# A change to a kernel

A Trainium2 kernel in Tile for eight cores. Each change is traced through the code before it is run; then its result is given, and at the end why.

## The inputs

From the reference program:

~~~python
kernel_name = 'mk_prb_d1_jaxref_r8_953e90'
~~~

The reference program's inputs, by name, type and shape, before any split over the cores:

~~~text
L0_attn_x: bfloat16 [8, 512, 128]
L0_attn_Wq: bfloat16 [128, 128]
L0_attn_bq: bfloat16 [128]
L0_attn_Wk: bfloat16 [128, 128]
L0_attn_bk: bfloat16 [128]
L0_attn_Wv: bfloat16 [128, 128]
L0_attn_bv: bfloat16 [128]
L0_attn_Wpos: bfloat16 [128, 128]
L0_attn_Wf: bfloat16 [128, 128]
L0_attn_bf: bfloat16 [128]
L0_attn_u: bfloat16 [16, 8]
L0_attn_v: bfloat16 [16, 8]
L0_attn_gamma: bfloat16 [128]
L0_attn_beta: bfloat16 [128]
L0_ffn_W13: bfloat16 [8, 128, 688]
L0_ffn_W2: bfloat16 [8, 344, 128]
L0_ffn_Wr: bfloat16 [128, 8]
~~~

## The kernel

This version passes the check below.

~~~python
import math
import ml_dtypes
import numpy as np
from concourse import bass, mybir
BF = mybir.dt.bfloat16
F32 = mybir.dt.float32
A = mybir.AluOpType
AF = mybir.ActivationFunctionType
AX = mybir.AxisListType
S, D, H, HD, E, F = 512, 128, 16, 8, 8, 344
EPS = 1e-5
SCALE = 1.0 / math.sqrt(128.0)
LO, HI = 1e-26, 1e26
N1 = 2
def input_shard_spec():
    return {"L0_attn_x": (("core_a", "core_b", "hbm"), None, None)}
def _tables():
    w = 1.0 / 10000.0 ** (np.arange(0.0, D, 2.0) / D)
    w2 = np.concatenate([w, w])[:, None]
    m = np.arange(S)[None, :]
    c_tab = np.cos((S - 1 - m) * w2)
    s_tab = np.sin((S - 1 - m) * w2)
    def pe(pos):
        return np.concatenate([np.sin(pos * w[:, None]), np.cos(pos * w[:, None])], 0)
    sel = np.zeros((128, 4, 144))
    for s in range(4):
        for b in range(4):
            h = 4 * b + s
            for c in range(8):
                sel[32 * b + c, s, 8 * h + c] = 1
            sel[32 * b + 8, s, 128 + h] = 1
    keep = np.ones((128, 64))
    keep[127, 48:] = 0
    p = np.arange(128)[:, None]
    c = np.arange(128)[None, :]
    mask_u = (p >= c).astype(np.float32)
    slot = np.concatenate([((p // 8) % 4 == s) for s in range(4)] + [(p // 8 == h) for h in range(16)], 1)
    iota = np.tile(np.arange(8.0), (128, 4))
    parts = dict(
        ident=np.eye(128), slot=slot, iota=iota,
        c0=c_tab[:, :256], s0=s_tab[:, :256], c1=c_tab[:, 256:], s1=s_tab[:, 256:],
        pl=pe(m), pu=pe(m - S), mu=mask_u, keep=keep, sel=sel.reshape(128, -1),
    )
    off, at = {}, 0
    for k, v in parts.items():
        off[k] = (at, at + v.shape[1])
        at += v.shape[1]
    return np.concatenate(list(parts.values()), 1).astype(ml_dtypes.bfloat16), off
def kernel(tc, ins, outs):
    nc = tc.nc
    out = outs[0]
    g = {k.replace("L0_", "").replace("attn_", "").replace("ffn_", ""): v for k, v in ins.items()}
    consts, off = _tables()
    cd = nc.inline_tensor(consts, name="k_consts")
    early = off["c0"][0]
    with tc.sbuf_pool(name="sb", bufs=1) as sb, tc.sbuf_pool(name="wk", bufs=3) as wk, tc.sbuf_pool(
        name="ep", bufs=8
    ) as ep, tc.psum_pool(name="ps", bufs=1) as ps:
        def bank(tag, dt=F32, n=512):
            return ps.tile([128, n], dt, tag=tag, bufs=6 if tag == "sc" else 1, name=tag)
        dmy = sb.tile([128, 2], F32, name="dmy")
        nc.vector.memset(dmy[:], 1.0)
        nc.scalar.activation(out=dmy[:, 1:2], in_=dmy[:, 0:1], func=AF.Sqrt)
        rows = sb.tile([8, 128], BF, name="rows")
        nc.vector.memset(rows[:], 0.0)
        rows2 = sb.tile([2, 128], BF, name="rows2")
        ones = sb.tile([128, 512], BF, name="ones")
        nc.vector.memset(ones[:], 1.0)
        x = sb.tile([128, 4, 128], BF, name="x")
        nc.sync.dma_start(out=x[:], in_=g["x"][0, :, :].rearrange("(p t) d -> p t d", t=4))
        ct = sb.tile([128, consts.shape[1]], BF, name="ct")
        nc.scalar.dma_start(out=ct[:, 0:early], in_=cd[:, 0:early])
        wr = sb.tile([128, 8], BF, name="wr")
        wqkv = sb.tile([128, 3, 128], BF, name="wqkv")
        w13 = sb.tile([128, E, 2 * F], BF, name="w13")
        wpos = sb.tile([128, 128], BF, name="wpos")
        wpv = g["Wpos"].rearrange("(w two) c -> two w c", two=2)
        w2 = sb.tile([128, E, 3, 128], BF, name="w2")
        wf = sb.tile([128, 128], BF, name="wf")
        def row(t, i, n, eng):
            src = g[n]
            src = src[:, :].flatten() if len(src.shape) == 2 else src[:]
            eng.dma_start(out=t[i : i + 1, :], in_=src.rearrange("(a b) -> a b", a=1))
        nc.scalar.dma_start(out=wqkv[:, 0, :], in_=g["Wq"][:, :])
        for i, n in enumerate(("bq", "u", "v", "gamma", "beta")):
            row(rows, i, n, nc.sync)
        nc.scalar.dma_start(out=wr[:], in_=g["Wr"][:, :])
        nc.sync.dma_start(out=wpos[0:64, :], in_=wpv[0, :, :])
        nc.sync.dma_start(out=wpos[64:128, :], in_=wpv[1, :, :])
        nc.sync.dma_start(out=ct[:, early : off["pl"][0]], in_=cd[:, early : off["pl"][0]])
        nc.sync.dma_start(out=w13[:, 0:1, :], in_=g["W13"][0:1, :, :].rearrange("e p f -> p e f"))
        nc.sync.dma_start(out=wqkv[:, 1, :], in_=g["Wk"][:, :])
        nc.sync.dma_start(out=wqkv[:, 2, :], in_=g["Wv"][:, :])
        nc.sync.dma_start(out=w13[:, 1:N1, :], in_=g["W13"][1:N1, :, :].rearrange("e p f -> p e f"))
        for e0, e1 in ((0, N1), (N1, E)):
            for k in range(3):
                n = 128 if k < 2 else 88
                nc.sync.dma_start(
                    out=w2[0:n, e0:e1, k, :],
                    in_=g["W2"][e0:e1, 128 * k : 128 * k + n, :].rearrange("e p d -> p e d"),
                )
            if e0 == 0:
                nc.sync.dma_start(out=ct[:, off["pl"][0] :], in_=cd[:, off["pl"][0] :])
                for i, n in enumerate(("bv", "bf")):
                    row(rows2, i, n, nc.sync)
                nc.sync.dma_start(out=wf[:], in_=g["Wf"][:, :])
        nc.sync.dma_start(out=w13[:, N1:E, :], in_=g["W13"][N1:E, :, :].rearrange("e p f -> p e f"))
        def c_(k):
            return ct[:, off[k][0] : off[k][1]]
        ident = c_("ident")
        slot0 = off["slot"][0]
        pl, pu = c_("pl"), c_("pu")
        muu = c_("mu").bitcast(mybir.dt.uint16)
        va_ = sb.tile([128, 4, 16, 32], BF, name="vaug")
        nc.gpsimd.memset(va_[:], 0.0)
        nc.gpsimd.memset(va_[:, :, :, 8:9], 1.0)
        rp = sb.tile([128, 16, 513], BF, name="rp")
        nc.gpsimd.memset(rp[:, :, 512:513], 0.0)
        zT = sb.tile([128, 513], BF, name="zT")
        nc.gpsimd.memset(zT[:, 512:513], 0.0)
        st = sb.tile([128, 4, 6], F32, name="st")
        mv = sb.tile([128, 4, 2], F32, name="mv")
        for t in range(4):
            nc.vector.bn_stats(st[:, t, :], x[:, t, :])
        for t in range(4):
            nc.vector.bn_aggr(mv[:, t, :], st[:, t, :])
        va = sb.tile([128, 2, 4], F32, name="va")
        nc.vector.tensor_scalar(out=va[:, 0, :], in0=mv[:, :, 1], scalar1=EPS, scalar2=None, op0=A.add)
        nc.vector.tensor_scalar(
            out=va[:, 1, :], in0=mv[:, :, 1], scalar1=1.0 + EPS, scalar2=EPS * EPS, op0=A.mult, op1=A.add
        )
        rstd = sb.tile([128, 2, 4], F32, name="rstd")
        nc.scalar.activation(out=va[:], in_=va[:], func=AF.Sqrt)
        nc.scalar.activation(out=dmy[:, 1:2], in_=va[:, 0, 0:1], func=AF.Silu)
        nc.vector.reciprocal(rstd[:], va[:])
        xn = sb.tile([128, 4, 128], BF, name="xn")
        z = sb.tile([128, 4, 128], BF, name="z")
        for dst, i in ((z, 1), (xn, 0)):
            for t in range(4):
                nc.vector.tensor_scalar(
                    out=dst[:, t, :], in0=x[:, t, :], scalar1=mv[:, t, 0:1], scalar2=rstd[:, i, t : t + 1],
                    op0=A.subtract, op1=A.mult,
                )
        xT = sb.tile([128, 512], BF, name="xT")
        xnT = sb.tile([128, 512], BF, name="xnT")
        def transposed(src, tag):
            p = ps.tile([128, 512], BF, tag=tag, bufs=6 if tag == "sc" else 1, name="tp")
            for t in range(4):
                nc.tensor.transpose(p[:, 128 * t : 128 * t + 128], src[:, t, :], ident)
            return p
        lg = bank("ud")
        def p_logits():
            for t in range(4):
                nc.tensor.matmul(
                    lg[:, 8 * t : 8 * t + 8], lhsT=xT[:, 128 * t : 128 * t + 128], rhs=wr[:], start=True, stop=True
                )
            nc.tensor.matmul(lg[:, 32:40], lhsT=ones[:, 0:128], rhs=wr[:], start=True, stop=True)
        col = sb.tile([128, 8], F32, name="col")
        col2 = sb.tile([128, 2], F32, name="col2")
        betac = sb.tile([128, 1], BF, name="betac")
        wg = sb.tile([128, 3, 128], BF, name="wg")
        bias = sb.tile([128, 2], F32, name="bias")
        tmpb = sb.tile([128, 1], F32, name="tmpb")
        bvt = sb.tile([128, 1], BF, name="bvt")
        dg = sb.tile([128, 3, 128], BF, name="dg")
        wpt = sb.tile([128, 256], BF, name="wpt")
        wps = sb.tile([128, 16, 256], BF, name="wps")
        zb = sb.tile([128, 1], F32, name="zb")
        zb16 = sb.tile([128, 1], BF, name="zb16")
        kb16 = sb.tile([128, 1], BF, name="kb16")
        kb = sb.tile([128, 1], F32, name="kb")
        qu = sb.tile([128, 512], BF, name="qu")
        qv = sb.tile([128, 512], BF, name="qv")
        kmat = sb.tile([128, 512], BF, name="kmat")
        km = sb.tile([128, 4, 512], BF, name="km")
        qss = sb.tile([128, 512], F32, name="qss")
        sdg = sb.tile([128, 64], F32, name="sdg")
        vss = sb.tile([128, 512], BF, name="vss")
        z4 = zT[:, 0:512].rearrange("k (p t) -> k t p", t=4)
        z41 = zT[:, 1:513].rearrange("k (p t) -> k t p", t=4)
        def p_z():
            nc.scalar.activation(
                out=z4, in_=transposed(z, "sc")[:].rearrange("k (t p) -> k t p", t=4), func=AF.Identity, accum_out=zb[:]
            )
            nc.vector.tensor_scalar(out=zb16[:], in0=zb[:], scalar1=-1.0 / S, scalar2=None, op0=A.mult)
        def p_cols():
            cp = ps.tile([128, 8], BF, tag="sc", bufs=6, name="cp")
            nc.tensor.transpose(cp[:], rows[:], ident[0:8, 0:8])
            nc.vector.tensor_copy(out=col[:], in_=cp[:])
            nc.vector.tensor_copy(out=betac[:], in_=col[:, 4:5])
            nc.vector.tensor_scalar(out=wg[:, 0, :], in0=wqkv[:, 0, :], scalar1=col[:, 3:4], scalar2=None, op0=A.mult)
            bp = bank("sc")
            nc.tensor.matmul(bp[:, 0:1], lhsT=wqkv[:, 0, :], rhs=betac[:], start=True, stop=True)
            nc.vector.tensor_tensor(out=tmpb[:], in0=bp[:, 0:1], in1=col[:, 0:1], op=A.add)
            nc.vector.tensor_scalar(out=bias[:, 0:2], in0=col[:, 1:3], scalar1=tmpb[:], scalar2=None, op0=A.add)
        def p_cols2():
            cp = ps.tile([128, 2], BF, tag="sc", bufs=6, name="cp2")
            nc.tensor.transpose(cp[:], rows2[:], ident[0:2, 0:2])
            nc.vector.tensor_copy(out=col2[:], in_=cp[:])
            bp = bank("sc")
            nc.tensor.matmul(bp[:, 1:2], lhsT=wqkv[:, 2, :], rhs=betac[:], start=True, stop=True)
            nc.vector.tensor_tensor(out=bvt[:], in0=bp[:, 1:2], in1=col2[:, 0:1], op=A.add)
            nc.vector.tensor_scalar(out=dg[:, 1, :], in0=ident, scalar1=col2[:, 1:2], scalar2=None, op0=A.mult)
        def p_wpos():
            wp = ps.tile([128, 128], BF, tag="sc", bufs=6, name="wp")
            nc.tensor.transpose(wp[:], wpos[:], ident)
            nc.vector.tensor_copy(out=wpt[:, 0:128], in_=wp[:])
            nc.vector.tensor_scalar(out=wpt[:, 128:192], in0=wp[:, 64:128], scalar1=-1.0, scalar2=None, op0=A.mult)
            nc.vector.tensor_copy(out=wpt[:, 192:256], in_=wp[:, 0:64])
        def p_wps(h):
            nc.gpsimd.tensor_scalar(
                out=wps[:, h, :], in0=wpt[:], scalar1=ct[:, slot0 + 4 + h : slot0 + 5 + h], scalar2=0.0,
                op0=A.mult, op1=A.add,
            )
        def p_q():
            pr = bank("sc")
            nc.tensor.matmul(pr[:], lhsT=wg[:, 0, :], rhs=zT[:, 0:512], start=True, stop=True)
            nc.scalar.activation(out=qv[:], in_=pr[:], func=AF.Identity, bias=bias[:, 1:2])
            nc.scalar.activation(out=qu[:], in_=pr[:], func=AF.Identity, bias=bias[:, 0:1])
        def p_kb():
            nc.vector.tensor_scalar(out=wg[:, 1:3, :], in0=wqkv[:, 1:3, :], scalar1=col[:, 3:4], scalar2=None, op0=A.mult)
            kp = bank("ud")
            nc.tensor.matmul(kp[:, 0:1], lhsT=wg[:, 1, :], rhs=zb16[:], start=True, stop=True)
            nc.vector.tensor_copy(out=kb16[:], in_=kp[:, 0:1])
            nc.vector.tensor_copy(out=kb[:], in_=kb16[:])
        def p_k():
            pr = bank("sc")
            nc.tensor.matmul(pr[:], lhsT=wg[:, 1, :], rhs=zT[:, 0:512], start=True, stop=True)
            nc.scalar.activation(out=kmat[:], in_=pr[:], func=AF.Identity, bias=kb[:])
        def p_km(s):
            nc.gpsimd.tensor_scalar(
                out=km[:, s, :], in0=kmat[:], scalar1=ct[:, slot0 + s : slot0 + s + 1], scalar2=0.0,
                op0=A.mult, op1=A.add,
            )
        def p_v():
            vp = bank("sc")
            for t in range(4):
                nc.tensor.matmul(
                    vp[:, 128 * t : 128 * t + 128], lhsT=zT[:, 128 * t : 128 * t + 128], rhs=wg[:, 2, :],
                    start=True, stop=True,
                )
            nc.scalar.copy(va_[:, :, :, 0:8], vp[:].rearrange("p (t h d) -> p t h d", t=4, d=8))
        def p_sq():
            nc.vector.tensor_scalar(out=dg[:, 0, :], in0=ident, scalar1=bias[:, 0:1], scalar2=None, op0=A.mult)
            nc.vector.tensor_scalar(out=dg[:, 2, :], in0=ident, scalar1=kb[:], scalar2=None, op0=A.mult)
            qs = bank("rv")
            for t in range(4):
                o = qs[:, 128 * t : 128 * t + 128]
                nc.tensor.matmul(o, lhsT=z4[:, t, :], rhs=wg[:, 0, :], start=True, stop=False)
                nc.tensor.matmul(o, lhsT=ones[:, 0:128], rhs=dg[:, 0, :], start=False, stop=True)
            nc.vector.tensor_copy(out=qss[:], in_=qs[:])
        def p_sk():
            ks = bank("rv")
            for t in range(4):
                nc.tensor.matmul(
                    ks[:, 128 * t : 128 * t + 128], lhsT=z41[:, t, :], rhs=wg[:, 1, :], start=True, stop=False
                )
                nc.tensor.matmul(
                    ks[:, 128 * t : 128 * t + 128], lhsT=ones[:, 0:128], rhs=dg[:, 2, :], start=False, stop=True
                )
            nc.vector.tensor_tensor(out=qss[:], in0=ks[:], in1=qss[:], op=A.mult)
            nc.vector.tensor_reduce(
                out=sdg[:], in_=qss[:].rearrange("p (h d) -> p h d", d=8), axis=AX.X, op=A.add
            )
        def p_sv():
            vs = bank("sc")
            for t in range(4):
                nc.tensor.matmul(
                    vs[:, 128 * t : 128 * t + 128], lhsT=z41[:, t, :], rhs=wg[:, 2, :], start=True, stop=True
                )
            nc.vector.tensor_copy(out=vss[:], in_=vs[:])
        def rotate(h, eng):
            tt = wk.tile([128, 2, 2, 256], BF, name="tt")
            for i in range(2):
                r = bank("sc")
                for k in range(2):
                    nc.tensor.matmul(
                        r[:, 256 * k : 256 * k + 256],
                        lhsT=wps[:, h, 128 * k : 128 * k + 128],
                        rhs=qv[:, 256 * i : 256 * i + 256],
                        start=True,
                        stop=True,
                    )
                nc.vector.tensor_tensor(
                    out=tt[:, i].rearrange("p k c -> p (k c)"),
                    in0=r[:],
                    in1=ct[:, off["c0"][0] + 512 * i : off["c0"][0] + 512 * i + 512],
                    op=A.mult,
                )
            eng.tensor_tensor(
                out=rp[:, h, 0:512].rearrange("p (i c) -> p i c", i=2), in0=tt[:, :, 0, :], in1=tt[:, :, 1, :], op=A.add
            )
        xcs = {}
        def scaled(e, tag):
            cb = ps.tile([128, 2, 512], BF, tag=tag, bufs=6 if tag == "sc" else 1, name="cb")
            for k in range(2):
                for t in range(4):
                    nc.tensor.transpose(
                        cb[:, k, 128 * t : 128 * t + 128], cw[:, t, e + k : e + k + 1].to_broadcast([128, 128]), ident
                    )
            xc = sb.tile([128, 2, 512], BF, name=f"xc{e}")
            nc.vector.tensor_tensor(
                out=xc[:], in0=cb[:],
                in1=xnT[:].rearrange("p (a c) -> p a c", a=1).to_broadcast([128, 2, 512]), op=A.mult,
            )
            xcs[e], xcs[e + 1] = xc[:, 0, :], xc[:, 1, :]
        def hidden1(e, f, t0, nt):
            n = 128 if f < 2 else 88
            c0, c1 = 128 * t0, 128 * (t0 + nt)
            h1 = bank("sc")
            nc.tensor.matmul(
                h1[0:n, 0 : c1 - c0], lhsT=w13[:, e, 128 * f : 128 * f + n], rhs=xnT[:, c0:c1], start=True, stop=True
            )
            sl = wk.tile([128, 512], BF, name="sl", bufs=4)
            nc.scalar.activation(out=sl[0:n, 0 : c1 - c0], in_=h1[0:n, 0 : c1 - c0], func=AF.Silu)
            return sl
        def hidden3(e, f, t0, nt, sl, copy=False):
            n = 128 if f < 2 else 88
            c0, c1 = 128 * t0, 128 * (t0 + nt)
            cn = c1 - c0
            h3 = bank("sc")
            nc.tensor.matmul(
                h3[0:n, 0:cn], lhsT=w13[:, e, F + 128 * f : F + 128 * f + n], rhs=xcs[e][:, c0:c1],
                start=True, stop=True,
            )
            hh = wk.tile([128, 512], BF, name="hh", bufs=4)
            if copy:
                h3s = wk.tile([128, 512], BF, name="h3s")
                nc.scalar.copy(h3s[0:n, 0:cn], h3[0:n, 0:cn])
                h3 = h3s
            nc.vector.tensor_tensor(out=hh[0:n, 0:cn], in0=h3[0:n, 0:cn], in1=sl[0:n, 0:cn], op=A.mult)
            return hh
        def ffn(e0, e1, y, between, middle={}, depth=2, halves=0, start=0, upto=None, hs=None):
            todo = [(e, f, 0, 4) for e in range(e0, e1 - halves) for f in range(3)]
            for t0 in (0, 2) if halves else ():
                todo += [(e, f, t0, 2) for e in range(e1 - halves, e1) for f in range(3)]
            put = []
            for i, (e, f, t0, nt) in enumerate(todo):
                put += [(i, t) for t in range(t0, t0 + nt)]
            def where(t):
                return (y[t // 2], t % 2) if halves else (y, t)
            ends = {}
            for i, t in put:
                k = t // 2 if halves else 0
                ends.setdefault(k, [(i, t), None])[1] = (i, t)
            hs = {} if hs is None else hs
            for i in range(start, len(todo) + depth if upto is None else upto):
                if i < len(todo):
                    sl = hidden1(*todo[i])
                    for fn in middle.get(i, ()):
                        fn()
                    hs[i] = hidden3(*todo[i], sl, copy=i > 3 and i % 3 == 2 and todo[i][3] == 4)
                j = i - depth
                if j >= 0:
                    e, f, t0, nt = todo[j]
                    n = 128 if f < 2 else 88
                    hh = hs.pop(j)
                    for t in range(t0, t0 + nt):
                        yb_, k = where(t)
                        first, last = ends[t // 2 if halves else 0]
                        nc.tensor.matmul(
                            yb_[:, 128 * k : 128 * k + 128],
                            lhsT=hh[0:n, 128 * (t - t0) : 128 * (t - t0) + 128],
                            rhs=w2[0:n, e, f, :],
                            start=(j, t) == first,
                            stop=(j, t) == last,
                            skip_group_check=True,
                        )
                for fn in between.get(i, ()):
                    fn()
            return hs
        cw = sb.tile([128, 4, 8], BF, name="cw")
        def p_route():
            swr = sb.tile([128, 8], F32, name="swr")
            nc.vector.tensor_copy(out=swr[:], in_=lg[:, 32:40])
            ms = sb.tile([128, 4, 8], F32, name="ms")
            nc.vector.tensor_tensor(
                out=ms[:],
                in0=mv[:, :, 0:1].to_broadcast([128, 4, 8]),
                in1=swr[:].rearrange("p (a e) -> p a e", a=1).to_broadcast([128, 4, 8]),
                op=A.mult,
            )
            lc = sb.tile([128, 4, 8], F32, name="lc")
            nc.vector.tensor_tensor(
                out=lc[:], in0=lg[:, 0:32].rearrange("p (t e) -> p t e", t=4), in1=ms[:], op=A.subtract
            )
            mx = sb.tile([128, 4, 8], F32, name="mx")
            mi = sb.tile([128, 4, 8], mybir.dt.uint32, name="mi")
            for t in range(4):
                nc.vector.max(mx[:, t, :], lc[:, t, :])
            for t in range(4):
                nc.vector.max_index(mi[:, t, :], mx[:, t, :], lc[:, t, :])
            dl = sb.tile([128, 4], F32, name="dl")
            nc.vector.tensor_tensor(out=dl[:], in0=mx[:, :, 0], in1=mx[:, :, 1], op=A.subtract)
            nc.vector.tensor_tensor(out=dl[:], in0=dl[:], in1=rstd[:, 0, :], op=A.mult)
            th = sb.tile([128, 4], F32, name="th")
            nc.scalar.activation(out=th[:], in_=dl[:], func=AF.Tanh, scale=0.5)
            mif = sb.tile([128, 4, 2], F32, name="mif")
            nc.vector.tensor_copy(out=mif[:], in_=mi[:, :, 0:2])
            cwp = sb.tile([128, 2, 4, 8], F32, name="cwp")
            for k in range(2):
                nc.vector.tensor_tensor(
                    out=cwp[:, k],
                    in0=c_("iota").rearrange("p (t e) -> p t e", t=4),
                    in1=mif[:, :, k : k + 1].to_broadcast([128, 4, 8]),
                    op=A.is_equal,
                )
            w12 = sb.tile([128, 4, 2], F32, name="w12")
            nc.vector.tensor_scalar(out=w12[:, :, 0], in0=th[:], scalar1=0.5, scalar2=0.5, op0=A.mult, op1=A.add)
            nc.vector.tensor_scalar(out=w12[:, :, 1], in0=th[:], scalar1=-0.5, scalar2=0.5, op0=A.mult, op1=A.add)
            for k in range(2):
                nc.vector.tensor_tensor(
                    out=cwp[:, k], in0=cwp[:, k], in1=w12[:, :, k : k + 1].to_broadcast([128, 4, 8]), op=A.mult
                )
            nc.vector.tensor_tensor(out=cw[:], in0=cwp[:, 0], in1=cwp[:, 1], op=A.add)
        def rot_half(h, i, tt, tag):
            r = bank(tag)
            for k in range(2):
                nc.tensor.matmul(
                    r[:, 256 * k : 256 * k + 256],
                    lhsT=wps[:, h, 128 * k : 128 * k + 128],
                    rhs=qv[:, 256 * i : 256 * i + 256],
                    start=True,
                    stop=True,
                )
            nc.vector.tensor_tensor(
                out=tt[:, i].rearrange("p k c -> p (k c)"),
                in0=r[:],
                in1=ct[:, off["c0"][0] + 512 * i : off["c0"][0] + 512 * i + 512],
                op=A.mult,
            )
        avs, es = [], {}
        def values(s):
            av = bank("rv")
            for J in range(4):
                for B in range(4):
                    nc.tensor.matmul(
                        av[32 * B : 32 * B + 32, :],
                        lhsT=va_[:, J, 4 * B + s, :],
                        rhs=es[4 * s + J][:, B, :],
                        start=J == 0,
                        stop=J == 3,
                        tile_position=(0, 32 * B),
                        skip_group_check=True,
                    )
            a = sb.tile([128, 512], BF, name=f"avs{s}")
            (nc.scalar.copy if s == 3 else nc.vector.tensor_copy)(a[:], av[:])
            avs.append(a)
        def quad(n, fills):
            s, J = divmod(n, 4)
            scs = []
            ud = bank("ud")
            ee = ep.tile([128, 4, 512], BF, name="ee")
            es[n] = ee
            c0 = max(0, 128 * J - 1)
            c1 = 128 * J + 127
            lo = 1 if J == 0 else 0
            ks = slice(128 * J, 128 * J + 128)
            tt = wk.tile([128, 2, 2, 256], BF, name="tt") if s < 3 else None
            hr = 4 * J + s + 1
            place = {} if s == 3 else {-1: 0, 3: 1}
            if s in (1, 2) and J == 1:
                place = {0: 0, 3: 1}
            if -1 in place:
                rot_half(hr, 0, tt, "sc" if n == 0 else "rv")
            for B in range(4):
                nc.tensor.matmul(
                    ud[:, 128 * B + lo : 128 * B + 128], lhsT=pu[:, ks],
                    rhs=rp[:, 4 * B + s, 128 * J + lo : 128 * J + 128],
                    start=True, stop=True, skip_group_check=True,
                )
            for B in range(4):
                h = 4 * B + s
                sc = bank("sc")
                scs.append(sc)
                if J:
                    nc.tensor.matmul(
                        sc[:, 0:c0], lhsT=pu[:, ks], rhs=rp[:, h, 1 : 128 * J],
                        start=True, stop=False, skip_group_check=True,
                    )
                nc.tensor.matmul(
                    sc[:, c0:512], lhsT=pl[:, ks], rhs=rp[:, h, c0:512],
                    start=J == 0, stop=False, skip_group_check=True,
                )
                nc.vector.copy_predicated(sc[:, c0:c1], muu[:, lo:128], ud[:, 128 * B + lo : 128 * B + 128])
                if B in fills:
                    fills[B]()
                if B in place:
                    rot_half(hr, place[B], tt, "sc" if place[B] else "rv")
            if s < 3:
                (nc.vector if J == 3 else nc.gpsimd).tensor_tensor(
                    out=rp[:, hr, 0:512].rearrange("p (i c) -> p i c", i=2),
                    in0=tt[:, :, 0, :], in1=tt[:, :, 1, :], op=A.add,
                )
            if s and J == 0:
                values(s - 1)
            for B in range(4):
                nc.tensor.matmul(
                    scs[B][:],
                    lhsT=km[32 * B : 32 * B + 32, s, ks],
                    rhs=qu[32 * B : 32 * B + 32, :],
                    start=False,
                    stop=True,
                    tile_position=(32 * B, 0),
                    skip_group_check=True,
                )
            for B in range(4):
                nc.scalar.activation(out=ee[:, B, :], in_=scs[B][:], func=AF.Exp, scale=SCALE)
            for b in range(0, 4, 4 if n < 15 else 2):
                b1 = b + 4 if n < 15 else b + 2
                nc.gpsimd.affine_select(
                    out=ee[:, b:b1, c0:c1], in_=ee[:, b:b1, c0:c1], pattern=[[0, b1 - b], [-1, 128 - lo]],
                    compare_op=A.not_equal, fill=0.0, base=-lo, channel_multiplier=1,
                )
        w = sb.tile([128, 4, 16], BF, name="w")
        wv = sb.tile([128, 4, 144], BF, name="wv")
        def p_w():
            nc.scalar.activation(out=w[:].rearrange("p t h -> p (t h)"), in_=sdg[:], func=AF.Exp, scale=SCALE)
            nc.vector.tensor_tensor(
                out=wv[:, :, 128:144], in0=w[:], in1=c_("keep").rearrange("p (t h) -> p t h", t=4), op=A.mult
            )
            nc.vector.tensor_tensor(
                out=wv[:, :, 0:128].rearrange("p t (h d) -> p t h d", d=8),
                in0=vss[:].rearrange("p (t h d) -> p t h d", t=4, d=8),
                in1=wv[:, :, 128:144].rearrange("p t (h a) -> p t h a", a=1).to_broadcast([128, 4, 16, 8]),
                op=A.mult,
            )
        at = sb.tile([128, 4, 128], BF, name="at")
        aT = sb.tile([128, 512], BF, name="aT")
        ok = sb.tile([128, 4, 16], BF, name="ok")
        cnt = sb.tile([1, 1], F32, name="cnt")
        flag = sb.tile([1, 1], mybir.dt.int32, name="flag")
        yb = sb.tile([128, 512], F32, name="yb")
        mines = [sb.tile([128, 256], BF, name=f"mine{i}") for i in range(2)]
        everys = [sb.tile([128, 8, 256], BF, name=f"every{i}") for i in range(2)]
        def p_tk(i):
            tk = bank("rv")
            for k in range(2):
                t = 2 * i + k
                o = tk[:, 144 * k : 144 * k + 144]
                nc.tensor.matmul(o, lhsT=ident, rhs=wv[:, t, :], start=True, stop=False)
                for s in range(4):
                    nc.tensor.matmul(
                        o,
                        lhsT=avs[s][:].rearrange("k (p t) -> k t p", t=4)[:, t, :],
                        rhs=ct[:, off["sel"][0] + 144 * s : off["sel"][0] + 144 * s + 144],
                        start=False,
                        stop=s == 3,
                    )
            tkv = tk[:, 0:288].rearrange("p (t c) -> p t c", t=2)
            sums = tkv[:, :, 128:144]
            low = sb.tile([128, 2, 16], F32, name=f"low{i}")
            nc.vector.tensor_scalar(out=low[:], in0=sums, scalar1=LO, scalar2=None, op0=A.is_ge)
            nc.vector.scalar_tensor_tensor(
                out=ok[:, 2 * i : 2 * i + 2, :], in0=sums, scalar=HI, in1=low[:], op0=A.is_le, op1=A.mult
            )
            rc = sb.tile([128, 2, 16], F32, name=f"rc{i}")
            nc.vector.reciprocal(rc[:], tkv[:, :, 128:144])
            nc.vector.tensor_tensor(
                out=at[:, 2 * i : 2 * i + 2, :].rearrange("p t (h d) -> p t h d", d=8),
                in0=tkv[:, :, 0:128].rearrange("p t (h d) -> p t h d", d=8),
                in1=rc[:].rearrange("p t (h a) -> p t h a", a=1).to_broadcast([128, 2, 16, 8]),
                op=A.mult,
            )
        def p_flag():
            fp = bank("rv")
            nc.tensor.matmul(
                fp[0:1, 0:64], lhsT=ones[:, 0:1], rhs=ok[:].rearrange("p t h -> p (t h)"), start=True, stop=True
            )
            nc.vector.tensor_reduce(out=cnt[:], in_=fp[0:1, 0:64], axis=AX.X, op=A.min)
            nc.vector.tensor_scalar(out=flag[:], in0=cnt[:], scalar1=127.5, scalar2=None, op0=A.is_lt)
        def p_aT():
            nc.scalar.copy(aT[:], transposed(at, "rv")[:])
        def p_out():
            fo = bank("rv")
            for t in range(4):
                o = fo[:, 128 * t : 128 * t + 128]
                nc.tensor.matmul(o, lhsT=aT[:, 128 * t : 128 * t + 128], rhs=wf[:], start=True, stop=True)
            nc.vector.tensor_tensor(out=yb[:], in0=fo[:], in1=ya[:], op=A.add)
        def exact():
            with tc.For_i(0, 16, 1) as h:
                qm = wk.tile([128, 512], BF, name="qm", bufs=1)
                nc.vector.tensor_scalar(
                    out=qm[:], in0=qu[:], scalar1=ct[:, bass.ds(h + (slot0 + 4), 1)], scalar2=None, op0=A.mult
                )
                rh = wk.tile([128, 513], BF, name="rh", bufs=1)
                nc.vector.tensor_copy(out=rh[:], in_=rp[:, bass.ds(h, 1), :].rearrange("p a c -> p (a c)"))
                vh = wk.tile([128, 4, 8], BF, name="vh", bufs=1)
                nc.vector.tensor_copy(
                    out=vh[:], in_=va_[:, :, bass.ds(h, 1), 0:8].rearrange("p t a d -> p t (a d)")
                )
                oh = wk.tile([128, 4, 8], BF, name="oh", bufs=1)
                q4 = qm[:].rearrange("k (p t) -> k t p", t=4)
                l4 = rh[:, 0:512].rearrange("k (p t) -> k t p", t=4)
                u4 = rh[:, 1:513].rearrange("k (p t) -> k t p", t=4)
                for t in range(4):
                    best = None
                    for lhsT, rhs, op, base, sign in (
                        (l4, pl, A.is_ge, t, 1),
                        (u4, pu, A.is_ge, t + 2, -1),
                        (None, None, A.is_equal, t + 1, 1),
                    ):
                        sp = bank("rv")
                        nc.tensor.matmul(sp[:], lhsT=q4[:, t, :], rhs=kmat[:], start=True, stop=lhsT is None)
                        if lhsT is not None:
                            nc.tensor.matmul(sp[:], lhsT=lhsT[:, t, :], rhs=rhs, start=False, stop=True)
                        sx = wk.tile([128, 512], F32, name="sx", bufs=1)
                        nc.vector.tensor_copy(out=sx[:], in_=sp[:])
                        sm = wk.tile([128, 512], F32, name="sm", bufs=2)
                        nc.gpsimd.affine_select(
                            out=sm[:], in_=sx[:], pattern=[[-sign, 512]], compare_op=op, fill=-3.0e38,
                            base=sign * base, channel_multiplier=4 * sign,
                        )
                        if best is not None:
                            nc.vector.tensor_tensor(out=sm[:], in0=sm[:], in1=best[:], op=A.max)
                        best = sm
                    top = wk.tile([128, 1], F32, name="top", bufs=1)
                    nc.vector.tensor_reduce(out=top[:], in_=best[:], axis=AX.X, op=A.max)
                    nc.vector.tensor_scalar(
                        out=best[:], in0=best[:], scalar1=top[:], scalar2=None, op0=A.subtract
                    )
                    eb = wk.tile([128, 512], BF, name="eb", bufs=1)
                    den = wk.tile([128, 1], F32, name="den", bufs=1)
                    nc.scalar.activation(out=eb[:], in_=best[:], func=AF.Exp, scale=SCALE, accum_out=den[:])
                    nc.vector.reciprocal(den[:], den[:])
                    ebv = eb[:].rearrange("p (t c) -> p t c", t=4)
                    ebT = wk.tile([128, 512], BF, name="ebT", bufs=1)
                    nc.vector.tensor_copy(out=ebT[:], in_=transposed(ebv, "rv")[:])
                    vo = bank("rv")
                    for J in range(4):
                        nc.tensor.matmul(
                            vo[:, 0:8], lhsT=ebT[:, 128 * J : 128 * J + 128], rhs=vh[:, J, :],
                            start=J == 0, stop=J == 3,
                        )
                    nc.vector.tensor_scalar(
                        out=oh[:, t, :], in0=vo[:, 0:8], scalar1=den[:], scalar2=None, op0=A.mult
                    )
                nc.vector.tensor_copy(out=at[:, :, bass.ds(h * 8, 8)], in_=oh[:])
            p_aT()
            p_out()
            nc.scalar.activation(out=dmy[:, 1:2], in_=dmy[:, 0:1], func=AF.Silu)
        with tc.manual_schedule(engines={mybir.EngineType.PE, mybir.EngineType.Pool}):
            wu = bank("rv")
            for i in range(7):
                nc.tensor.matmul(wu[:], lhsT=ones[:, 0:128], rhs=ones[:], start=True, stop=True)
            nc.scalar.copy(xT[:], transposed(x, "sc")[:])
            p_z()
            nc.vector.tensor_copy(out=xnT[:], in_=transposed(xn, "sc")[:])
            p_cols()
            p_wpos()
            p_wps(0)
            p_logits()
            p_q()
            p_kb()
            p_route()
            rotate(0, nc.vector)
            for h in (4, 8, 12):
                p_wps(h)
            first = [(e, f) for e in range(N1) for f in range(3)]
            sls, hhs = {}, {}
            def g1(i):
                sls[i] = hidden1(*first[i], 0, 4)
            def g3(i):
                hhs[i] = hidden3(*first[i], 0, 4, sls.pop(i), copy=True)
            def gy(i):
                e, f = first[i]
                n = 128 if f < 2 else 88
                hh = hhs.pop(i)
                for t in range(4):
                    nc.tensor.matmul(
                        yp[:, 128 * t : 128 * t + 128], lhsT=hh[0:n, 128 * t : 128 * t + 128], rhs=w2[0:n, e, f, :],
                        start=i == 0 and t == 0, stop=False, skip_group_check=True,
                    )
            g1(0)
            p_k()
            g1(1)
            rotate(4, nc.gpsimd)
            g1(2)
            p_km(0)
            p_wps(1)
            p_wps(5)
            scaled(0, "rv")
            yp = bank("rv")
            g3(0)
            rotate(8, nc.gpsimd)
            g3(1)
            g3(2)
            gy(0)
            g1(3)
            g3(3)
            rotate(12, nc.vector)
            gy(1)
            g1(4)
            g3(4)
            gy(2)
            p_v()
            g1(5)
            nc.scalar.activation(out=dmy[0:88, 1:2], in_=sls[5][0:88, 0:1], func=AF.Exp)
            g3(5)
            gy(3)
            p_cols2()
            ya = sb.tile([128, 512], F32, name="ya")
            def p_ya():
                for t in range(4):
                    o = yp[:, 128 * t : 128 * t + 128]
                    for lhsT, rhs in (
                        (ident, x[:, t, :]),
                        (ones[:, 0:128], dg[:, 1, :]),
                        (bvt[:].to_broadcast([128, 128]), wf[:]),
                    ):
                        nc.tensor.matmul(
                            o, lhsT=lhsT, rhs=rhs, start=False, stop=False, skip_group_check=True
                        )
                nc.scalar.copy(ya[:], yp[:])
            fills = {
                0: {0: lambda: gy(4), 1: lambda: gy(5), 2: p_ya},
                12: {},
                13: {3: p_sq},
                14: {3: p_sk},
                15: {3: lambda: scaled(N1, "rv")},
            }
            for n in range(16):
                if n < 10:
                    p_wps(4 * ((n + 2) % 4) + (n + 2) // 4 + 1)
                if n in (1, 5, 9):
                    p_km(n // 4 + 1)
                quad(n, fills.get(n, {}))
            ys = [bank("ud"), bank("sc")]
            carry = ffn(
                N1, E, ys,
                {
                    0: [p_sv],
                    1: [lambda: scaled(N1 + 2, "rv"), p_w],
                    4: [lambda: p_tk(0)],
                    6: [lambda: p_tk(1), lambda: scaled(N1 + 4, "sc")],
                    8: [p_flag],
                    9: [p_aT],
                    11: [p_out],
                },
                middle={2: [lambda: values(3)]},
                halves=2,
                upto=3 * (E - N1 - 2) + 1,
            )
        bad = nc.values_load(flag[0:1, 0:1], min_val=0, max_val=1)
        with tc.If(bad == 1, preferred_fallthrough_block=False):
            exact()
        with tc.manual_schedule(engines={mybir.EngineType.PE}):
            ffn(N1, E, ys, {}, halves=2, start=3 * (E - N1 - 2) + 1, hs=carry)
        with tc.collective(
            replica_groups=[list(range(8))], shared_outs=[e[:] for e in everys], sems=2
        ) as cc:
            for i in range(2):
                nc.vector.tensor_tensor(
                    out=mines[i][:], in0=ys[i][:, 0:256], in1=yb[:, 256 * i : 256 * i + 256], op=A.add
                )
                cc.remote_dma_broadcast_einops(
                    everys[i][:], mines[i][:], remote_sem=cc.sems[i], repeat="R p f -> S p R f"
                )
            for i in range(2):
                cc.wait_inc(cc.sems[i], 16, acquire=[everys[i][:]])
                for k in range(2):
                    (nc.sync if k else nc.scalar).dma_start(
                        out=out[4 * k : 4 * k + 4, :, :].rearrange("r (p t) d -> p r t d", t=4)[:, :, 2 * i : 2 * i + 2, :],
                        in_=everys[i][:, 4 * k : 4 * k + 4, :].rearrange("p r (t d) -> p r t d", t=2),
                    )
~~~

## The check

Each version is built for the chip and then run in the instruction-level simulator with its race detector on. The run must end, and the outputs must be finite and agree with the reference within bounds. A version can fail by a data race, a semaphore race, a deadlock, NaN or inf, wrong values, a read of memory that it has not written, or a refusal by the build. The simulator fills memory that was never written with NaN and refuses most reads of bytes that still belong to an earlier tile. Tile gives a tile its slot at its first write; tiles of one tag take their slots in the order in which the code first writes them, while other ready work may be reordered; a deadlock over slots is found when the kernel is built.

## Change 1, to the kernel above

~~~diff
--- before.py
+++ after.py
@@ -57,7 +57,7 @@
         name="ep", bufs=8
     ) as ep, tc.psum_pool(name="ps", bufs=1) as ps:
         def bank(tag, dt=F32, n=512):
-            return ps.tile([128, n], dt, tag=tag, bufs=6 if tag == "sc" else 1, name=tag)
+            return ps.tile([128, n], dt, tag=tag, bufs=7 if tag == "sc" else 1, name=tag)
         dmy = sb.tile([128, 2], F32, name="dmy")
         nc.vector.memset(dmy[:], 1.0)
         nc.scalar.activation(out=dmy[:, 1:2], in_=dmy[:, 0:1], func=AF.Sqrt)
@@ -144,7 +144,10 @@
         xT = sb.tile([128, 512], BF, name="xT")
         xnT = sb.tile([128, 512], BF, name="xnT")
         def transposed(src, tag):
-            p = ps.tile([128, 512], BF, tag=tag, bufs=6 if tag == "sc" else 1, name="tp")
+            if isinstance(tag, str):
+                p = ps.tile([128, 512], BF, tag=tag, bufs=7 if tag == "sc" else 1, name="tp")
+            else:
+                p = tag[:].bitcast(BF)[:, 0:512]
             for t in range(4):
                 nc.tensor.transpose(p[:, 128 * t : 128 * t + 128], src[:, t, :], ident)
             return p
@@ -184,7 +187,7 @@
             )
             nc.vector.tensor_scalar(out=zb16[:], in0=zb[:], scalar1=-1.0 / S, scalar2=None, op0=A.mult)
         def p_cols():
-            cp = ps.tile([128, 8], BF, tag="sc", bufs=6, name="cp")
+            cp = ps.tile([128, 8], BF, tag="sc", bufs=7, name="cp")
             nc.tensor.transpose(cp[:], rows[:], ident[0:8, 0:8])
             nc.vector.tensor_copy(out=col[:], in_=cp[:])
             nc.vector.tensor_copy(out=betac[:], in_=col[:, 4:5])
@@ -194,7 +197,7 @@
             nc.vector.tensor_tensor(out=tmpb[:], in0=bp[:, 0:1], in1=col[:, 0:1], op=A.add)
             nc.vector.tensor_scalar(out=bias[:, 0:2], in0=col[:, 1:3], scalar1=tmpb[:], scalar2=None, op0=A.add)
         def p_cols2():
-            cp = ps.tile([128, 2], BF, tag="sc", bufs=6, name="cp2")
+            cp = ps.tile([128, 2], BF, tag="sc", bufs=7, name="cp2")
             nc.tensor.transpose(cp[:], rows2[:], ident[0:2, 0:2])
             nc.vector.tensor_copy(out=col2[:], in_=cp[:])
             bp = bank("sc")
@@ -202,7 +205,7 @@
             nc.vector.tensor_tensor(out=bvt[:], in0=bp[:, 1:2], in1=col2[:, 0:1], op=A.add)
             nc.vector.tensor_scalar(out=dg[:, 1, :], in0=ident, scalar1=col2[:, 1:2], scalar2=None, op0=A.mult)
         def p_wpos():
-            wp = ps.tile([128, 128], BF, tag="sc", bufs=6, name="wp")
+            wp = ps.tile([128, 128], BF, tag="sc", bufs=7, name="wp")
             nc.tensor.transpose(wp[:], wpos[:], ident)
             nc.vector.tensor_copy(out=wpt[:, 0:128], in_=wp[:])
             nc.vector.tensor_scalar(out=wpt[:, 128:192], in0=wp[:, 64:128], scalar1=-1.0, scalar2=None, op0=A.mult)
@@ -243,14 +246,14 @@
         def p_sq():
             nc.vector.tensor_scalar(out=dg[:, 0, :], in0=ident, scalar1=bias[:, 0:1], scalar2=None, op0=A.mult)
             nc.vector.tensor_scalar(out=dg[:, 2, :], in0=ident, scalar1=kb[:], scalar2=None, op0=A.mult)
-            qs = bank("rv")
+            qs = bank("sc")
             for t in range(4):
                 o = qs[:, 128 * t : 128 * t + 128]
                 nc.tensor.matmul(o, lhsT=z4[:, t, :], rhs=wg[:, 0, :], start=True, stop=False)
                 nc.tensor.matmul(o, lhsT=ones[:, 0:128], rhs=dg[:, 0, :], start=False, stop=True)
             nc.vector.tensor_copy(out=qss[:], in_=qs[:])
         def p_sk():
-            ks = bank("rv")
+            ks = bank("sc")
             for t in range(4):
                 nc.tensor.matmul(
                     ks[:, 128 * t : 128 * t + 128], lhsT=z41[:, t, :], rhs=wg[:, 1, :], start=True, stop=False
@@ -292,7 +295,7 @@
             )
         xcs = {}
         def scaled(e, tag):
-            cb = ps.tile([128, 2, 512], BF, tag=tag, bufs=6 if tag == "sc" else 1, name="cb")
+            cb = ps.tile([128, 2, 512], BF, tag=tag, bufs=7 if tag == "sc" else 1, name="cb")
             for k in range(2):
                 for t in range(4):
                     nc.tensor.transpose(
@@ -431,7 +434,7 @@
             )
         avs, es = [], {}
         def values(s):
-            av = bank("rv")
+            av = bank("sc")
             for J in range(4):
                 for B in range(4):
                     nc.tensor.matmul(
@@ -462,7 +465,7 @@
             if s in (1, 2) and J == 1:
                 place = {0: 0, 3: 1}
             if -1 in place:
-                rot_half(hr, 0, tt, "sc" if n == 0 else "rv")
+                rot_half(hr, 0, tt, "sc" if n == 0 else "sc")
             for B in range(4):
                 nc.tensor.matmul(
                     ud[:, 128 * B + lo : 128 * B + 128], lhsT=pu[:, ks],
@@ -486,7 +489,7 @@
                 if B in fills:
                     fills[B]()
                 if B in place:
-                    rot_half(hr, place[B], tt, "sc" if place[B] else "rv")
+                    rot_half(hr, place[B], tt, "sc" if place[B] else "sc")
             if s < 3:
                 (nc.vector if J == 3 else nc.gpsimd).tensor_tensor(
                     out=rp[:, hr, 0:512].rearrange("p (i c) -> p i c", i=2),
@@ -534,7 +537,7 @@
         mines = [sb.tile([128, 256], BF, name=f"mine{i}") for i in range(2)]
         everys = [sb.tile([128, 8, 256], BF, name=f"every{i}") for i in range(2)]
         def p_tk(i):
-            tk = bank("rv")
+            tk = bank("sc")
             for k in range(2):
                 t = 2 * i + k
                 o = tk[:, 144 * k : 144 * k + 144]
@@ -562,17 +565,18 @@
                 in1=rc[:].rearrange("p t (h a) -> p t h a", a=1).to_broadcast([128, 2, 16, 8]),
                 op=A.mult,
             )
+        spare = None
         def p_flag():
-            fp = bank("rv")
+            fp = spare
             nc.tensor.matmul(
                 fp[0:1, 0:64], lhsT=ones[:, 0:1], rhs=ok[:].rearrange("p t h -> p (t h)"), start=True, stop=True
             )
             nc.vector.tensor_reduce(out=cnt[:], in_=fp[0:1, 0:64], axis=AX.X, op=A.min)
             nc.vector.tensor_scalar(out=flag[:], in0=cnt[:], scalar1=127.5, scalar2=None, op0=A.is_lt)
-        def p_aT():
-            nc.scalar.copy(aT[:], transposed(at, "rv")[:])
-        def p_out():
-            fo = bank("rv")
+        def p_aT(tag="sc"):
+            nc.scalar.copy(aT[:], transposed(at, tag)[:, :])
+        def p_out(fo=None):
+            fo = bank("sc") if fo is None else fo
             for t in range(4):
                 o = fo[:, 128 * t : 128 * t + 128]
                 nc.tensor.matmul(o, lhsT=aT[:, 128 * t : 128 * t + 128], rhs=wf[:], start=True, stop=True)
@@ -600,7 +604,7 @@
                         (u4, pu, A.is_ge, t + 2, -1),
                         (None, None, A.is_equal, t + 1, 1),
                     ):
-                        sp = bank("rv")
+                        sp = spare
                         nc.tensor.matmul(sp[:], lhsT=q4[:, t, :], rhs=kmat[:], start=True, stop=lhsT is None)
                         if lhsT is not None:
                             nc.tensor.matmul(sp[:], lhsT=lhsT[:, t, :], rhs=rhs, start=False, stop=True)
@@ -625,8 +629,8 @@
                     nc.vector.reciprocal(den[:], den[:])
                     ebv = eb[:].rearrange("p (t c) -> p t c", t=4)
                     ebT = wk.tile([128, 512], BF, name="ebT", bufs=1)
-                    nc.vector.tensor_copy(out=ebT[:], in_=transposed(ebv, "rv")[:])
-                    vo = bank("rv")
+                    nc.vector.tensor_copy(out=ebT[:], in_=transposed(ebv, spare)[:, :])
+                    vo = spare
                     for J in range(4):
                         nc.tensor.matmul(
                             vo[:, 0:8], lhsT=ebT[:, 128 * J : 128 * J + 128], rhs=vh[:, J, :],
@@ -636,11 +640,11 @@
                         out=oh[:, t, :], in0=vo[:, 0:8], scalar1=den[:], scalar2=None, op0=A.mult
                     )
                 nc.vector.tensor_copy(out=at[:, :, bass.ds(h * 8, 8)], in_=oh[:])
-            p_aT()
-            p_out()
+            p_aT(spare)
+            p_out(spare)
             nc.scalar.activation(out=dmy[:, 1:2], in_=dmy[:, 0:1], func=AF.Silu)
         with tc.manual_schedule(engines={mybir.EngineType.PE, mybir.EngineType.Pool}):
-            wu = bank("rv")
+            wu = bank("sc")
             for i in range(7):
                 nc.tensor.matmul(wu[:], lhsT=ones[:, 0:128], rhs=ones[:], start=True, stop=True)
             nc.scalar.copy(xT[:], transposed(x, "sc")[:])
@@ -679,8 +683,8 @@
             p_km(0)
             p_wps(1)
             p_wps(5)
-            scaled(0, "rv")
-            yp = bank("rv")
+            scaled(0, "sc")
+            yp = bank("sc")
             g3(0)
             rotate(8, nc.gpsimd)
             g3(1)
@@ -717,7 +721,7 @@
                 12: {},
                 13: {3: p_sq},
                 14: {3: p_sk},
-                15: {3: lambda: scaled(N1, "rv")},
+                15: {3: lambda: scaled(N1, "sc")},
             }
             for n in range(16):
                 if n < 10:
@@ -726,14 +730,17 @@
                     p_km(n // 4 + 1)
                 quad(n, fills.get(n, {}))
             ys = [bank("ud"), bank("sc")]
+            def p_spare():
+                nonlocal spare
+                spare = bank("sc")
             carry = ffn(
                 N1, E, ys,
                 {
                     0: [p_sv],
-                    1: [lambda: scaled(N1 + 2, "rv"), p_w],
+                    1: [lambda: scaled(N1 + 2, "sc"), p_w],
                     4: [lambda: p_tk(0)],
                     6: [lambda: p_tk(1), lambda: scaled(N1 + 4, "sc")],
-                    8: [p_flag],
+                    8: [p_spare, p_flag],
                     9: [p_aT],
                     11: [p_out],
                 },
~~~

### Trace

1. Hunks in order.
 - `bank`: tag "sc" goes from 6 to 7 buffers.
 - `transposed`: accepts a tag string or an existing tile, the latter via `tag[:].bitcast(BF)[:, 0:512]`.
 - `cp`, `cp2`, `wp`, `cb`: bufs 7.
 - `p_sq`, `p_sk`, `values`, `p_tk`: "rv" becomes "sc".
 - `rot_half` calls: both arms "sc".
 - `spare = None`; `p_flag` uses `spare`; `p_aT` and `p_out` take arguments.
 - `exact`: `sp`, `ebT`'s transpose, `vo`, `aT` and `fo` all use `spare`.
 - `wu`, `scaled(0)`, `yp`, `scaled(N1)`, `scaled(N1 + 2)`: "sc".
 - `p_spare` allocates `spare` at trip 8, ahead of `p_flag`.

2. Is PSUM over-subscribed? The Trainium skill's PSUM page gives 8 banks of 2 KiB per partition. Tag "ud" takes 1 and "sc" takes 7. Every former "rv" site is in the diff: `wu`, `scaled(0)`, `yp`, `qs`, `ks`, `av`, both `rot_half` calls, `tk`, `fp`, `aT`, `fo`, `sp`, `ebT`, `vo`, and the `scaled` calls for N1 and N1+2. With no "rv" tile left, the total is 1 + 7 = 8. The widest tile, `cb`, is 2 x 512 x 2 = 2048 bytes, one bank. It fits exactly.

3. Does each new name have a value before use? `spare = None` is local to `kernel`; `p_spare` declares `nonlocal spare`, legal in a nested function. The list `8: [p_spare, p_flag]` sets it before `p_flag` reads it. `exact()` is called after that `ffn` returns. The `between` call `fn()` on `p_aT` gives `tag="sc"`, and on `p_out` gives `fo=None`, so a bank. In the tile branch `transposed` returns an access pattern, indexed again by `[:, :]`; a tile takes the same index.

4. Is the bitcast view legal? `spare` is [128, 512] F32, 2048 bytes a partition; read as BF it is 1024 elements, and `[:, 0:512]` covers the first 1024 bytes. Transposes write columns 128t to 128t+128, t = 0..3, from BF sources, so the output dtype matches the input. Every run starts on a 4-byte boundary and has even length, so each pair fills an aligned word. ScalarE and VectorE may read BF from PSUM. Nothing printed contradicts a size-changing bitcast on a contiguous last dimension; the builder's own lines for it are not printed.

5. Can long-lived "sc" tiles starve the early section? `yp` is first written by `gy(0)` and last read by `ya`'s copy in quad 0's fill 2. That leaves 6 slots for `r`, `h1`, `h3`, `vp`, `cp2` and `bp`. Each of these is fully written by consecutive PE instructions and evacuated by VectorE or ScalarE without needing a later PE instruction. Strict rotation over slots would make the seventh tile after `yp` wait on `yp`; but slots come from a free pool, and the original already kept `ys[1]` in "sc" across many more than six later tiles. The only tile held for a later PE instruction here is `yp`.

6. Quad 0 by hand: `rot_half(hr, 0)` takes a slot and VectorE releases it. Scores B=0,1,2 take slots while `yp` is held; fills 0 and 1 write `yp`, and fill 2 finishes it. Score B=3 is a fourth. The worst case is 4 scores + `yp` + one rotation = 6 of 7. Then four `km` matmuls complete the scores, and the Exps free them.

7. Quad 4 (s=1, J=0): rotations at -1 and 3, four scores, then `values(0)` takes `av` before the `km` matmuls. The held set is 4 scores; `av` is a fifth, and two rotations may be pending, making 7. Can `av` wait on something behind it? A rotation's release is the VectorE product into `tt`; `tt` has 3 buffers and is freed by earlier adds. `av` reads `es[0]` to `es[3]`, whose Exps and selects belong to quads already past their `km` matmuls. No cycle.

8. Does `ee` reuse close a cycle? Quad 8 reuses the slots of quads 0..3, last read by `values(0)` in quad 4, earlier on PE; quad 12 reuses 4..7, read by `values(1)` in quad 8. Both precede the waiting Exp.

9. Last quads: quad 13 holds 4 scores, then `qs`; quad 14 adds `ks`; quad 15 adds `cb`. Each is a fifth tile with an independent reader: `qss`'s copy, the product with `qss`, and the `xc` product.

10. `ffn`, upto 13: `ys[1]` is first written at i=2 (j=0, t=2). `spare` is first written at i=8 by `p_flag`, after that trip's `h1` and `h3`, in code order. From then on two slots are held and five rotate among `h1`, `h3`, `aT`'s transpose and `fo`. At i=6 `tk`, `cb`, `h1`, `h3` and `ys[1]` make five. In trip 2 `values(3)` sits between `h1` and `h3`; ScalarE frees `h1` and `av`. No shortage.

11. Does one `spare` in `exact` lose data between uses? Each `sp` group starts with `start=True` and is copied to `sx` before the next group writes. `ebT` copies the transposed block before `vo` writes columns 0..8; `oh` reads `vo` before the next `sp`. Accesses to one tile give read-write orderings, and the loop's back edge is a full barrier. `p_aT(spare)` is copied to `aT` before `p_out(spare)` writes.

12. Are stale written bits harmful in moved tiles? `yp` clears its bank with `start` at i=0, t=0, and its other columns then overwrite. `av` starts each quadrant at J=0. `sp`, `vo` and `fo` use `start=True`. As the PSUM page of the Trainium skill states, clearing covers bank x written quadrants, and no two accumulating groups share a bank and quadrant while an interrupted group still depends on its bits.

13. Unread `wu`: its slot returns after PE writes only; the next user is PE in program order with full rows, so no row-tile clash arises.

14. After the If, `spare` is released and the remaining trips use free slots; nothing inside the If allocates "sc".

15. Weighing: no fault followed. The riskiest new access is the BF view of `spare` in `exact`, closed by the 1024-byte in-bounds range with matching dtypes; the riskiest slot count is quad 4, closed by four held tiles out of seven. The forecast is a pass, with some doubt left for slot scheduling and the bitcast.

Verdict before the run: it passes the check (chance of passing: 77 in 100).

### Result

The version passed the check.

## Why change 1 passed

A near version deadlocked:

~~~text
concourse.bass_interp.DeadlockException: Deadlock detected!
Tile sc_1479 (needed by I-1459, BassTileConditionalBlock from kernel.py::745) is waiting for a slot of tag 'sc' (without tag= or offset=, a tile's tag is its name) of pool 'ps' (bufs=7); only 1 of that tag's slots is held (by sc_1189), but this control-flow block can't start until as many are free as its body uses.
If the tiles on a line above must be live at the same time, raise bufs= for their tag or give some of them another tag.
Core 0, ins I-1688, InstMatmult from kernel.py::311 deadlocked waiting for instruction I-1679, InstMatmult from kernel.py::578 to start in instruction I-1688
[cut]
~~~

From that version to this one:

~~~diff
--- before.py
+++ after.py
@@ -145,5 +145,8 @@
         xnT = sb.tile([128, 512], BF, name="xnT")
         def transposed(src, tag):
-            p = ps.tile([128, 512], BF, tag=tag, bufs=7 if tag == "sc" else 1, name="tp")
+            if isinstance(tag, str):
+                p = ps.tile([128, 512], BF, tag=tag, bufs=7 if tag == "sc" else 1, name="tp")
+            else:
+                p = tag[:].bitcast(BF)[:, 0:512]
             for t in range(4):
                 nc.tensor.transpose(p[:, 128 * t : 128 * t + 128], src[:, t, :], ident)
@@ -563,6 +566,7 @@
                 op=A.mult,
             )
+        spare = None
         def p_flag():
-            fp = bank("sc")
+            fp = spare
             nc.tensor.matmul(
                 fp[0:1, 0:64], lhsT=ones[:, 0:1], rhs=ok[:].rearrange("p t h -> p (t h)"), start=True, stop=True
@@ -570,8 +574,8 @@
             nc.vector.tensor_reduce(out=cnt[:], in_=fp[0:1, 0:64], axis=AX.X, op=A.min)
             nc.vector.tensor_scalar(out=flag[:], in0=cnt[:], scalar1=127.5, scalar2=None, op0=A.is_lt)
-        def p_aT():
-            nc.scalar.copy(aT[:], transposed(at, "sc")[:])
-        def p_out():
-            fo = bank("sc")
+        def p_aT(tag="sc"):
+            nc.scalar.copy(aT[:], transposed(at, tag)[:, :])
+        def p_out(fo=None):
+            fo = bank("sc") if fo is None else fo
             for t in range(4):
                 o = fo[:, 128 * t : 128 * t + 128]
@@ -601,5 +605,5 @@
                         (None, None, A.is_equal, t + 1, 1),
                     ):
-                        sp = bank("sc")
+                        sp = spare
                         nc.tensor.matmul(sp[:], lhsT=q4[:, t, :], rhs=kmat[:], start=True, stop=lhsT is None)
                         if lhsT is not None:
@@ -626,6 +630,6 @@
                     ebv = eb[:].rearrange("p (t c) -> p t c", t=4)
                     ebT = wk.tile([128, 512], BF, name="ebT", bufs=1)
-                    nc.vector.tensor_copy(out=ebT[:], in_=transposed(ebv, "sc")[:])
-                    vo = bank("sc")
+                    nc.vector.tensor_copy(out=ebT[:], in_=transposed(ebv, spare)[:, :])
+                    vo = spare
                     for J in range(4):
                         nc.tensor.matmul(
@@ -637,6 +641,6 @@
                     )
                 nc.vector.tensor_copy(out=at[:, :, bass.ds(h * 8, 8)], in_=oh[:])
-            p_aT()
-            p_out()
+            p_aT(spare)
+            p_out(spare)
             nc.scalar.activation(out=dmy[:, 1:2], in_=dmy[:, 0:1], func=AF.Silu)
         with tc.manual_schedule(engines={mybir.EngineType.PE, mybir.EngineType.Pool}):
@@ -727,4 +731,7 @@
                 quad(n, fills.get(n, {}))
             ys = [bank("ud"), bank("sc")]
+            def p_spare():
+                nonlocal spare
+                spare = bank("sc")
             carry = ffn(
                 N1, E, ys,
@@ -734,5 +741,5 @@
                     4: [lambda: p_tk(0)],
                     6: [lambda: p_tk(1), lambda: scaled(N1 + 4, "sc")],
-                    8: [p_flag],
+                    8: [p_spare, p_flag],
                     9: [p_aT],
                     11: [p_out],
~~~

The riskiest place is entry to `exact()`. `ys = [bank("ud"), bank("sc")]` puts `ys[1]` in an "sc" slot from trip 2 of the first `ffn`; the `mines` additions free it only after the second `ffn`, which runs after the `tc.If`. So `ys[1]` holds one slot of 7 across the block.

The deciding rule comes from the message: a control-flow block "can't start until as many are free as its body uses". In the near version `sp`, the `ebT` transpose, `vo`, `aT`'s transpose and `fo` all took "sc" tiles inside the arm. One slot was held (by `sc_1189`, which must be `ys[1]`, since the code keeps that tile across the block and the message counts only one), six were free, and that was refused, so the body's demand was all 7. The holder could be freed only after the block: a cycle, although the tiles inside are used one after another.

Here the arm takes no "sc" tile. `p_spare` makes `spare`, and `p_flag` writes it at trip 8, so it gets its slot before the `If`; `exact()` reuses it through `sp = spare`, `vo = spare`, `p_aT(spare)` and `p_out(spare)`. The kernel before the change used tag "rv" in the arm, and no "rv" tile is held across it.

On a chip. No chip run of this version is shown, and a pass in the simulator leaves that open.

The trace in hindsight. The forecast was right. Step 14 comes closest: "nothing inside the If allocates "sc"" is the deciding fact, but the trace states it in passing. It never asks how many slots a block must find free at entry, and it does not connect this to `ys[1]` held across the block. Step 15 therefore names the BF view and quad 4 as the riskiest places.

Step 6 is false: "4 scores + `yp` + one rotation = 6 of 7". Quad 0 has `place = {-1: 0, 3: 1}`, two rotations, so the bound is 7 of 7, still a fit. Step 8 is loose: each quad makes one `ee`, so quads 8 to 11 reuse the slots of quads 0 to 3 one each, and quads 12 to 15 those of quads 4 to 7; its conclusion stands.

The pass settles the doubt over slot scheduling and shows that the builder accepts the bitcast view; whether the run entered `exact()` is not shown.

To carry over. When a pool tag is merged with one used inside a `tc.If` arm, count the slots held across the block and compare the rest with what the arm's body claims at entry, even if its tiles are used in turn. A tile first written before the block and reused inside adds no claim.
